# A change to a kernel

A Trainium2 kernel in raw Bass. Each change is traced through the code before it is run; then its result is given, and at the end why.

## The inputs

From the reference program:

~~~python
kernel_name = 'mk_perceiver_d2_seqx_r8_6b68b2'
~~~

The reference program's inputs, by name, type and shape:

~~~text
x: float32 [32, 64, 128]
ctx_768: float32 [32, 128, 96]
mask_BxS2_bf1: bool [32, 128]
L0_xattn_Wq: float32 [128, 1024]
L0_xattn_Wk: float32 [96, 1024]
L0_xattn_Wv: float32 [96, 1024]
L0_xattn_Wo: float32 [1024, 128]
L0_xattn_bo: float32 [128]
L0_attn_A_log: float32 [128, 16]
L0_attn_Dp: float32 [128]
L0_attn_W_xproj: float32 [128, 160]
L0_attn_b_xproj: float32 [160]
L0_attn_W_out: float32 [128, 128]
L0_attn_b_out: float32 [128]
L0_ffn_Wr: float32 [8, 128]
L0_ffn_A: float32 [8, 64, 128]
L0_ffn_Bw: float32 [8, 128, 64]
L1_xattn_Wq: float32 [128, 128]
L1_xattn_Wk: float32 [96, 128]
L1_xattn_Wv: float32 [96, 128]
L1_xattn_Wo: float32 [128, 128]
L1_attn_W: float32 [128, 384]
L1_ffn_q_node_w: float32 [15, 128]
L1_ffn_q_node_b: float32 [15]
L1_ffn_q_w1: float32 [16, 128, 64]
L1_ffn_q_b1: float32 [16, 64]
L1_ffn_q_w2: float32 [16, 64, 128]
L1_ffn_q_b2: float32 [16, 128]
L1_ffn_k_node_w: float32 [15, 128]
L1_ffn_k_node_b: float32 [15]
L1_ffn_k_w1: float32 [16, 128, 64]
L1_ffn_k_b1: float32 [16, 64]
L1_ffn_k_w2: float32 [16, 64, 128]
L1_ffn_k_b2: float32 [16, 128]
L1_ffn_v_node_w: float32 [15, 128]
L1_ffn_v_node_b: float32 [15]
L1_ffn_v_w1: float32 [16, 128, 64]
L1_ffn_v_b1: float32 [16, 64]
L1_ffn_v_w2: float32 [16, 64, 128]
L1_ffn_v_b2: float32 [16, 128]
~~~

## The kernel

This version passes the check below. Parts that the changes do not touch are left out, as marked.

~~~python
from contextlib import ExitStack
import numpy as np
import concourse.bass as bass
from concourse import mybir
F32 = mybir.dt.float32
BF16 = mybir.dt.bfloat16
U8 = mybir.dt.uint8
ALU = mybir.AluOpType
ACT = mybir.ActivationFunctionType
AX = mybir.AxisListType
P = 128
EPS = 1e-5
BIG = 1e30
MASK_NEG = -9000000000000000.0
STOP = 99
def wait(eng, sem, value):
    if isinstance(value, int) and value <= 0:
        return
    eng.wait_ge(sem, value)
def build(nc, A, out):
    B, S, D = 32, 64, 128
    KEYS, CD = 128, 96
    H = 16
    T = B * S // P
    CH = 4
    CT = T // CH
    CW = CT * P
    NS = 16
    E, R = 8, 64
    LV, LW = 16, 64
    NB = LV * LW // P
    NN = 15
    XA_SCALE = (64 ** -0.5, 8 ** -0.5)
    D_SCALE = float(D) ** -0.5
    def own_tiles(k):
        return CT if k == 0 else CT - 1
    def tiles_before(k, c, rest=False):
        return sum((CT - own_tiles(m) if rest else own_tiles(m)) * (CH if m < k else c) for m in range(k + 1))
    with ExitStack() as ctx:
        def sb(name, shape, dt=F32):
            return ctx.enter_context(nc.sbuf_tensor(name, shape, dt))
        def sem(name):
            return ctx.enter_context(nc.semaphore(name))
        bank = [ctx.enter_context(nc.psum_tensor(f"bank{n}", [P, 1024], F32)) for n in range(4)]
        def ps(n):
            return bank[n // 2][:, 512 * (n % 2):512 * (n % 2) + 512]
# ... lines 47 to 62 left out
        M = sb("M", [P, H, CD])
        N = sb("N", [CD, H, P])
        hmask = sb("hmask", [P, H])
        pool = sb("pool", [P, 17920])
        def at(o, shape, parts=P, dt=F32):
            n = int(np.prod(shape))
            words = n * (2 if dt is BF16 else 4) // 4
            v = pool[0:parts, o:o + words]
            if dt is not F32:
                v = v.bitcast(dt)
            if len(shape) == 2:
                v = v.rearrange("p (a b) -> p a b", b=shape[1])
            elif len(shape) == 3:
                v = v.rearrange("p (a b c) -> p a b c", b=shape[1], c=shape[2])
            return v
        qmT = [at(2048 * n, (2, H, S)) for n in range(2)]
        OT = [at(4096 + 2048 * n, (H, P), CD) for n in range(2)]
        prob = [at(8192 + 1024 * n, (8, KEYS)) for n in range(2)]
        PT = [at(10240 + 1024 * n, (8, P)) for n in range(2)]
# ... lines 82 to 96 left out
        wqT = at(8192, (H, P), 64)
        wkT = at(10240, (H, CD), 64)
        wvT = at(11776, (H, CD), 64)
        wo = at(13312, (H, P), 64)
        wx = sb("wx", [P, 160])
        wout = sb("wout", [P, P])
        bx = sb("bx", [P, 1])
        bbc = sb("bbc", [32, 1])
        alog = sb("alog", [P, NS])
        amin = sb("amin", [P, NS])
        dp = sb("dp", [P, 1])
        ddp = sb("ddp", [P, P])
        delta = at(0, (2048,))
        du = at(2048, (2048,))
        abar = [at(4096 + 2048 * n, (2048,)) for n in range(2)]
        bxs = [at(8192 + 512 * n, (512,)) for n in range(2)]
        hs = [at(9216 + 512 * n, (512,)) for n in range(2)]
        hc = [at(10240 + 512 * n, (512,)) for n in range(2)]
        tmp = [at(11264 + 512 * n, (512,)) for n in range(4)]
        yT = at(13312, (2048,))
        bcs = at(15360, (2048,), 96, BF16)
        bcf = at(16384, (512,), 32)
        bcr = at(16896, (512,), 32)
        bselb = sb("bselb", [96, 32, P], BF16)
        wrT = sb("wrT", [P, E])
        aT = at(0, (E * R // P, P))
        bw = at(512, (E * R // P, D))
        midT = [at(1024 + 2048 * n, (4, CW)) for n in range(2)]
        lg = sb("lg", [B, E])
        gt = sb("gt", [B, E, E])
        eq = sb("eq", [B, E, E])
        tri = sb("tri", [B, E, E])
        rank = sb("rank", [B, E])
        lmx = sb("lmx", [B, 2])
        gate = sb("gate", [B, E])
        gT = sb("gT", [E, B])
        esel = sb("esel", [E, 4, P])
        gx = sb("gx", [P, 4, B])
# ... lines 135 to 165 left out
        def S_(name):
            if name not in names:
                names[name] = sem(name)
            return names[name]
        phases = [0] * 5
        def end_phase(eng, k):
            phases[k] += 1
            eng.drain().then_inc(s_phase, 1)
            eng.wait_ge(s_phase, 5 * phases[k])
        def pt_bank(layer, hh):
            return ps(6 if layer and hh else 4)
# ... lines 177 to 203 left out
                def load(b, n):
                    if layer == 0:
                        src = A["ctx"][:, bass.ds(b, 1), :].rearrange("p a c -> p (a c)")
                        sp.dma_start(cx[:, n, :], src).then_inc(cx_in[n], 16)
                    else:
                        sp.dma_start(cxT[:, n, :], A["ctxT"][:, bass.ds(b * KEYS, KEYS)]).then_inc(cx_in[n], 16)
# ... lines 210 to 217 left out
            def stop():
                sp.wait_ge(ld["scan"], 112); sp.wait_ge(ld["tree"], 320); sp.wait_ge(ld["l1x"], 64); sp.wait_ge(ld["moe"], 16)
                sp.dma_start(out, x[:]).then_inc(s_out, 16)
                sp.wait_ge(s_out, 16)
# ... lines 222 to 240 left out
        def _(g):
# ... lines 242 to 279 left out
            def layernorm(k):
                g.wait_ge(S_("ln_r"), k + 1)
                for c in range(CH):
                    g.wait_ge(S_("ln_ev"), CH * k + c + 1)
                    for m in range(own_tiles(k), CT):
                        t = CT * c + m
                        g.tensor_scalar(xn[:, c % 2, m, :], x[:, t, :], mean[:, t:t + 1], rstd[:, t:t + 1],
                                        ALU.subtract, ALU.mult).then_inc(S_("ln_xng"), 1)
            def normalise(layer):
                recip, done = S_(f"xa_recip{layer}"), S_(f"xa_prob{layer}")
                g.sem_inc(done, 2)
                with g.Fori(0, T) as t:
                    for u in range(2):
                        g.wait_ge(recip, 2 * t + u + 1)
                        g.tensor_tensor(prob[u], prob[u], rs[:, u, :, None].broadcast_to([P, 8, KEYS]),
                                        ALU.mult).then_inc(done, 1)
            phases[1] += 1
            g.wait_ge(s_phase, 5)
            normalise(0)
            end_phase(g, 1)
            if STOP == 0: return
            layernorm(1)
            for n in range(NS):
                g.wait_ge(S_("sc_abar0"), n + 1)
                g.memset(abar[n % 2][:, 0:2048:S], 0.0).then_inc(S_("sc_abar"), 1)
            end_phase(g, 1)
            if STOP == 1: return
            layernorm(2)
            end_phase(g, 1)
            if STOP == 2: return
            layernorm(3)
            normalise(1)
            end_phase(g, 1)
            if STOP == 3: return
            layernorm(4)
            g.memset(pd, 0.0).then_inc(S_("pd_zero"), 1)
            g.memset(keep, 1.0).then_inc(S_("g3"), 1)
            g.wait_ge(S_("g3"), 1)
            for u in range(2):
                ku = keep[64 * u:64 * u + 64, :]
# ... lines 320 to 328 left out
        def _(pe):
            def norm_transposes(k):
                if k == 0:
                    pe.wait_ge(S_("consts"), 4)
                for c in range(CH):
                    pe.wait_ge(S_("ln_ev"), CH * k + c + 1)
                    for m in range(CT):
                        if m < own_tiles(k):
                            pe.wait_ge(S_("ln_xn"), tiles_before(k, c) + m + 1)
                        else:
                            pe.wait_ge(S_("ln_xng"), tiles_before(k, c, rest=True) + m - own_tiles(k) + 1)
                        tr = pe.transpose(ps(c % 2)[:, P * m:P * m + P], xn[:, c % 2, m, :], ident[:])
                    tr.then_inc(S_("ln_tr"), 1)
            def turns(layer, tb, u, hh):
                if tb is None:
                    return
                b = 2 * tb + u
                if hh == 0:
                    pe.wait_ge(S_(f"xa_prob{layer}"), b + 3)
                pe.wait_ge(S_(f"xa_ptev{layer}"), 2 * b + hh + 1)
                for j in range(4):
                    mm = pe.transpose(pt_bank(layer, hh)[:, P * j:P * j + P], prob[u][:, 4 * hh + j, :], ident[:])
                mm.then_inc(S_(f"xa_pt{layer}"), 1)
# ... lines 352 to 368 left out
                    def queries(c):
                        if tq is None:
                            return
                        wait(pe, q_out, 4 * tq + c)
                        for h in range(4):
                            mm = pe.matmul(ps(6)[0:CD, P * h:P * h + P], M[:, 4 * c + h, :],
                                           xnT[:, bass.ds(tq * P, P)], start=True, stop=True)
                        mm.then_inc(S_("xa_q0"), 1)
# ... lines 377 to 389 left out
                    def values(u, hh):
                        if tb is None:
                            return
                        b = 2 * tb + u
                        slot = 2 * (1 - f) + u
                        if hh == 0:
                            pe.wait_ge(cx_in[slot], 16 * group[0] + 16)
                        pe.wait_ge(S_("xa_ptev0"), 2 * b + hh + 2)
                        pe.wait_ge(S_("xa_oev0"), 2 * b + hh + 1)
                        pe.matmul(ps(5)[0:CD, :], cx[:, slot, :], PT[u][:, 4 * hh:4 * hh + 4, :],
                                  start=True, stop=True).then_inc(S_("xa_o0"), 1)
                    def project():
                        if tb is None:
                            return
                        pe.wait_ge(S_("xa_add0"), tb + 1)
                        pe.wait_ge(S_("xa_oev0"), 4 * tb + 4)
                        pe.matmul(ps(7)[:, 0:P], ones[:], rows[:, 0:P], start=True, stop=False)
                        for h in range(H):
                            if h == H // 2:
                                pe.wait_ge(S_("xa_oev0"), 4 * tb + 5)
                            mm = pe.matmul(ps(7)[:, 0:P], OT[1 - f][:, h, :], N[:, h, :], start=False, stop=(h == H - 1))
                        mm.then_inc(S_("xa_y0"), 1)
# ... lines 412 to 431 left out
            def xattn1():
                pe.wait_ge(ld["l1x"], 16 * 4)
                for c in range(8):
                    if c >= 2:
                        pe.wait_ge(S_("xa_kev"), c - 1)
                    pe.matmul(ps(6 + c % 2), wk1[:], ctxT[:, CW * c:CW * c + CW], start=True, stop=True).then_inc(S_("xa_k"), 1)
                pe.wait_ge(S_("xa_kev"), 8)
                pe.wait_ge(S_("xa_mask"), 1)
# ... lines 440 to 443 left out
                    def queries():
                        if tq is None:
                            return
                        wait(pe, S_("xa_add1"), tq - 1)
                        wait(pe, S_("xa_qev1"), tq)
                        pe.matmul(ps(7)[:, P:2 * P], wq1[:], xnT[:, bass.ds(tq * P, P)], start=True, stop=True).then_inc(S_("xa_q1"), 1)
# ... lines 450 to 463 left out
                    def project_values(u):
                        if tb is None:
                            return
                        slot = 2 * (1 - f) + u
                        pe.wait_ge(cx_in[slot], 16 * (B // 4) + 16 * group[0] + 16)
                        pe.wait_ge(S_("xa_oev1"), 2 * tb + u + 1)
                        pe.matmul(ps(5)[:, 0:P], cxT[:, slot, :], wv1[:], start=True, stop=True).then_inc(S_("xa_v1"), 1)
                    def values(u):
                        if tb is None:
                            return
                        b = 2 * tb + u
                        pe.wait_ge(S_("xa_vev1"), b + 1)
                        pe.wait_ge(S_("xa_ptev1"), 2 * b + 4)
                        for g in range(4):
                            mm = pe.matmul(ps(5)[32 * g:32 * g + 32, 0:4 * S], vs[:, u, 32 * g:32 * g + 32],
                                           PT[u][:, 2 * g:2 * g + 2, :], start=True, stop=True)
                        mm.then_inc(S_("xa_o1"), 1)
                    def project():
                        if tb is None:
                            return
                        pe.wait_ge(S_("xa_add1"), tb + 1)
                        pe.wait_ge(S_("xa_oev1"), 2 * tb + 3)
                        if tq is not None:
                            pe.wait_ge(S_("xa_qev1"), tq + 1)
                        for m in range(4):
                            mm = pe.matmul(ps(7)[:, 0:P], Om[1 - f][:, m, :], wo1[:], start=(m == 0), stop=(m == 3))
                        mm.then_inc(S_("xa_y1"), 1)
# ... lines 491 to 510 left out
            end_phase(pe, 2)
            if STOP == -1: return
            xattn0()
            end_phase(pe, 2)
            if STOP == 0: return
            norm_transposes(1)
            pe.wait_ge(ld["scan"], 16 * 7)
            pe.wait_ge(S_("ln_ev"), 2 * CH + 2)
            pe.wait_ge(S_("ddp"), 1)
            for c in range(CH):
                xc = xnT[:, CW * c:CW * c + CW]
                if c >= 2:
                    pe.wait_ge(S_("sc_d0"), c - 1)
                pe.matmul(ps(c % 2), wx[:, 0:D], xc, start=True, stop=True).then_inc(S_("sc_dp"), 1)
                if c >= 2:
                    pe.wait_ge(S_("sc_bcf"), c - 1)
                pe.matmul(ps(2 + c % 2)[0:32, :], wx[:, D:D + 32], xc, start=True, stop=True).then_inc(S_("sc_bc"), 1)
                pe.matmul(ps(4 + c), ddp[:], xc, start=True, stop=False)
            pe.wait_ge(S_("sc_split"), CH)
            pe.wait_ge(S_("g1"), 10)
            pe.wait_ge(S_("sc_delta"), CH)
            for k in range(4 * NS):
                n, c = divmod(k, 4)
                if k >= 2:
                    pe.wait_ge(S_("sc_bx"), k - 1)
                pe.matmul(ps(k % 2), bselb[:, n, :], bcs[:, CW * c:CW * c + CW], start=True, stop=True).then_inc(S_("sc_b"), 1)
                if k >= 2:
                    pe.wait_ge(S_("sc_hc"), k - 1)
                pe.matmul(ps(2 + k % 2), bselb[:, 16 + n, :], bcs[:, CW * c:CW * c + CW], start=True, stop=True).then_inc(S_("sc_c"), 1)
                if k >= 2:
                    pe.matmul(ps(4 + (k - 2) % 4), ident[:], hc[k % 2], start=False, stop=(k - 2) // 4 == NS - 1).then_inc(S_("sc_acc"), 1)
            for k in range(4 * NS, 4 * NS + 2):
                pe.wait_ge(S_("sc_hc"), k - 1)
                pe.matmul(ps(4 + (k - 2) % 4), ident[:], hc[k % 2], start=False, stop=True).then_inc(S_("sc_acc"), 1)
            for c in range(CH):
                pe.wait_ge(S_("sc_yT"), c + 1)
                for t in range(CT * c, CT * c + CT):
                    o = ps(c)[:, P * (t % CT):P * (t % CT) + P]
                    pe.matmul(o, ones[:], rows[:, P:2 * P], start=True, stop=False)
                    mm = pe.matmul(o, yT[:, P * t:P * t + P], wout[:], start=False, stop=True)
# ... lines 551 to 563 left out
            for c in range(CH):
                for k in range(4):
                    n = 4 * c + k
                    if n >= 2:
                        pe.wait_ge(S_("me_mev"), n - 1)
                    pe.matmul(ps(n % 2), aT[:, k, :], xnT[:, CW * c:CW * c + CW], start=True, stop=True).then_inc(S_("me_m"), 1)
                pe.wait_ge(S_("me_mev"), 4 * c + 4)
                for t in range(CT):
# ... lines 572 to 626 left out
            for c in range(CH):
                pe.matmul(ps(2 + c)[0:96, :], nw[:], xnT[:, CW * c:CW * c + CW], start=True, stop=True).then_inc(S_("tr_sc"), 1)
            for c in range(CH):
                pe.wait_ge(S_("tr_dec"), c + 1)
                pe.matmul(ps(2 + c)[0:96, :], pathb[:], decb[c % 2][:], start=True, stop=True).then_inc(S_("tr_z"), 1)
            pe.wait_ge(S_("tr_sel"), 2 * CH)
            def hidden(g2):
                c, w = divmod(g2, 3)
                r = slice(32 * w, 32 * w + LV)
                for k in range(NB):
                    n = NB * g2 + k
                    if n >= 4:
                        pe.wait_ge(S_("lf_h0" if n % 2 == 0 else "lf_h1"), (n - 4) // 2 + 1)
                    pe.matmul(ps(n % 4), lselb[r, k, :], seln[r, CW * c:CW * c + CW], start=True, stop=False)
                    pe.matmul(ps(n % 4), w1[:, w, P * k:P * k + P], xnT[:, CW * c:CW * c + CW], start=False,
                              stop=True).then_inc(S_("lf_pre"), 1)
# ... lines 643 to 675 left out
        def _(dve):
            def statistics(t):
                tile = bass.ds(t, 1)
                dve.bn_stats(st6[:, tile, :].rearrange("p a b -> p (a b)"),
                             x[:, tile, :].rearrange("p a b -> p (a b)")).then_inc(S_("ln_st"), 1)
            def add_chunk(c, y):
                xt = x[:, CT * c:CT * c + CT, :].rearrange("p a b -> p (a b)")
                dve.tensor_tensor(xt, y, xt, ALU.add).then_inc(S_("x_add"), 1)
                adds[0] += 1
                dve.wait_ge(S_("x_add"), adds[0])
                for t in range(CT * c, CT * c + CT):
                    statistics(t)
            adds = [0]
            def layernorm(k):
                me, ve, mo, vo = (st6[:, :, n] for n in (1, 2, 4, 5))
                dve.wait_ge(S_("ln_st"), T * (k + 1))
                dve.tensor_tensor(lnv[:, 0], me, mo, ALU.subtract).then_inc(S_("ln_a"), 1)
                dve.tensor_tensor(lnv[:, 1], ve, vo, ALU.add).then_inc(S_("ln_a"), 1)
                dve.tensor_tensor(lnv[:, 2], me, mo, ALU.add).then_inc(S_("ln_a"), 1)
                dve.wait_ge(S_("ln_a"), 5 * k + 3)
                dve.tensor_tensor(lnv[:, 0], lnv[:, 0], lnv[:, 0], ALU.mult).then_inc(S_("ln_a"), 1)
                dve.tensor_scalar(mean[:], lnv[:, 2], 0.5, None, ALU.mult).then_inc(S_("ln_a"), 1)
                dve.wait_ge(S_("ln_a"), 5 * k + 5)
                dve.scalar_tensor_tensor(out=lnv[:, 1], in0=lnv[:, 1], scalar=4.0 / D, in1=lnv[:, 0],
                                         op0=ALU.mult, op1=ALU.add).then_inc(S_("ln_mv"), 1)
                dve.wait_ge(S_("ln_std"), k + 1)
                dve.reciprocal(rstd[:], std[:]).then_inc(S_("ln_r"), 1)
                dve.wait_ge(S_("ln_r"), k + 1)
                for c in range(CH):
                    dve.wait_ge(S_("ln_ev"), CH * k + c + 1)
                    for m in range(own_tiles(k)):
                        t = CT * c + m
                        dve.tensor_scalar(xn[:, c % 2, m, :], x[:, t, :], mean[:, t:t + 1], rstd[:, t:t + 1],
                                          ALU.subtract, ALU.mult).then_inc(S_("ln_xn"), 1)
            def xattn(layer):
                n_q, n_o = ((4, 2), (1, 1))[layer]
                def sl(name):
                    return S_(f"xa_{name}{layer}")
                if layer == 0:
                    for c in range(4):
                        dve.wait_ge(S_("xa_m"), c + 1)
                        dve.tensor_scalar(M[:, 4 * c:4 * c + 4, :], ps(c)[:, 0:4 * CD].rearrange("p (a b) -> p a b", b=CD),
                                          XA_SCALE[0], None, ALU.mult).then_inc(S_("xa_w"), 1)
                        dve.wait_ge(S_("xa_n"), c + 1)
                        dve.tensor_copy(N[:, 4 * c:4 * c + 4, :],
                                        ps(4 + c)[0:CD, :].rearrange("p (a b) -> p a b", b=P)).then_inc(S_("xa_w"), 1)
                else:
                    dve.wait_ge(S_("hmask"), 1)
                    dve.tensor_reduce(gmask[:], hmask[:].rearrange("p (g m) -> p m g", m=4), AX.X, ALU.add).then_inc(S_("gmask"), 1)
                    dve.wait_ge(S_("gmask"), 1)
                    dve.tensor_scalar(hmask[:], hmask[:], XA_SCALE[1], None, ALU.mult).then_inc(S_("gmask"), 1)
                    dve.wait_ge(ld["msk"], 16)
                    dve.tensor_scalar(mrow, msk8, -1.0, BIG, ALU.add, ALU.mult).then_inc(S_("xa_mask"), 1)
                    for c in range(0, 8):
                        dve.wait_ge(S_("xa_k"), c + 1)
                        dve.tensor_copy(kTx[:, CW * c:CW * c + CW], ps(6 + c % 2)).then_inc(S_("xa_kev"), 1)
                    dve.wait_ge(S_("gmask"), 2)
                dve.sem_inc(sl("oev"), 1)
                dve.sem_inc(sl("add"), 1)
                def body(tq, ta, tb, f):
                    def queries(c):
                        if tq is None or c >= n_q:
                            return
                        dve.wait_ge(sl("q"), n_q * tq + c + 1)
                        wait(dve, sl("sc"), 2 * tq - 2)
                        if layer == 0:
                            dve.tensor_copy(qmT[1 - f][0:CD, :, 4 * c:4 * c + 4, :].rearrange("p u h t -> p h u t"),
                                            ps(6)[0:CD, :].rearrange("p (h u t) -> p h u t", u=2, t=S)).then_inc(sl("qev"), 1)
                        else:
                            q = ps(7)[:, P:2 * P].rearrange("p (u t) -> p u t", t=S)
                            dve.tensor_tensor(qmT[1 - f], q[:, :, None, :].broadcast_to([P, 2, H, S]),
                                              hmask[:, None, :, None].broadcast_to([P, 2, H, S]), ALU.mult).then_inc(sl("qev"), 1)
                    def maxima(u):
                        if ta is None:
                            return
                        dve.wait_ge(sl("sc"), 2 * ta + u + 1)
                        dve.tensor_reduce(nmx[:, u, :], bank[u][:, :].rearrange("p (j k) -> p j k", k=KEYS), AX.X, ALU.max,
                                          negate=True).then_inc(sl("mx"), 1)
                    def reciprocals(t, u):
                        if t is None:
                            return
                        dve.wait_ge(sl("exp"), 2 * t + u + 3)
                        dve.wait_ge(sl("prob"), 2 * t + u + 1)
                        dve.reciprocal(rs[:, u, :], sm[:, u, :]).then_inc(sl("recip"), 1)
                    def outputs(u, hh):
# ... lines 761 to 769 left out
                        else:
                            dve.tensor_tensor(Om[1 - f][:, :, 64 * u:64 * u + 64],
                                              ps(5)[:, 0:4 * S].rearrange("p (h t) -> p h t", t=S),
                                              gmask[:, :, None].broadcast_to([P, 4, S]), ALU.mult).then_inc(sl("oev"), 1)
                    def own_values(u):
                        if tb is None or layer == 0:
                            return
                        dve.wait_ge(sl("v"), 2 * tb + u + 1)
                        dve.wait_ge(sl("o"), 2 * tb + u + 1)
                        dve.tensor_copy(vs[:, u, :], ps(5)[:, 0:P]).then_inc(sl("vev"), 1)
                    def add():
                        if tb is None:
                            return
                        dve.wait_ge(sl("y"), tb + 3)
                        xt = x[:, bass.ds(tb, 1), :].rearrange("p a b -> p (a b)")
                        dve.tensor_tensor(xt, ps(7)[:, 0:P], xt, ALU.add).then_inc(sl("add"), 1)
                        dve.wait_ge(sl("add"), tb + 2)
                        statistics(tb)
                    if layer == 0:
# ... lines 789 to 795 left out
                    else:
# ... lines 797 to 804 left out
                        outputs(1, 0)
                    add()
                body(0, None, None, 1)
                body(1, 0, None, 0)
# ... lines 809 to 812 left out
                body(None, None, T - 1, 0)
            for c in range(CH):
                dve.wait_ge(ld[f"x{c}"], 16)
                for t in range(CT * c, CT * c + CT):
                    statistics(t)
            layernorm(0)
            end_phase(dve, 3)
            if STOP == -1: return
            xattn(0)
            end_phase(dve, 3)
            if STOP == 0: return
            layernorm(1)
            dve.wait_ge(ld["scan"], 16 * 7)
            dve.tensor_scalar(ddp[:], ident[:], dp[:, 0:1], None, ALU.mult).then_inc(S_("ddp"), 1)
            dve.wait_ge(S_("ln_ev"), 2 * CH + 2)
            for c in range(CH):
                cc = slice(CW * c, CW * c + CW)
                dve.wait_ge(S_("sc_t"), c + 1)
                dve.tensor_scalar(delta[:, cc], ps(c % 2), bx[:, 0:1], 0.0, ALU.add, ALU.max).then_inc(S_("sc_d0"), 1)
                dve.wait_ge(S_("sc_bc"), c + 1)
                if c:
                    dve.wait_ge(S_("sc_sp"), 5 * c)
                dve.tensor_scalar(bcf, ps(2 + c % 2)[0:32, :], bbc[:, 0:1], None, ALU.add).then_inc(S_("sc_bcf"), 1)
                dve.wait_ge(S_("sc_bcf"), c + 1)
                dve.tensor_copy(bcs[0:32, cc], bcf).then_inc(S_("sc_sp"), 1)
                dve.wait_ge(S_("sc_sp"), 5 * c + 1)
                dve.tensor_tensor(bcr, bcf, bcs[0:32, cc], ALU.subtract).then_inc(S_("sc_sp"), 1)
                dve.wait_ge(S_("sc_sp"), 5 * c + 2)
                dve.tensor_copy(bcs[32:64, cc], bcr).then_inc(S_("sc_sp"), 1)
                dve.wait_ge(S_("sc_sp"), 5 * c + 3)
                dve.tensor_copy(bcf, bcs[32:64, cc]).then_inc(S_("sc_sp"), 1)
                dve.wait_ge(S_("sc_sp"), 5 * c + 4)
                dve.tensor_tensor(bcf, bcr, bcf, ALU.subtract).then_inc(S_("sc_sp"), 1)
                dve.wait_ge(S_("sc_sp"), 5 * c + 5)
                dve.tensor_copy(bcs[64:96, cc], bcf).then_inc(S_("sc_split"), 1)
                dve.wait_ge(S_("sc_split"), c + 1)
            for c in range(CH):
                cc = slice(CW * c, CW * c + CW)
                dve.wait_ge(S_("sc_ln"), c + 1)
                dve.wait_ge(S_("sc_d0"), c + 1)
                dve.tensor_tensor(delta[:, cc], delta[:, cc], tmp[c], ALU.add).then_inc(S_("sc_delta"), 1)
                dve.wait_ge(S_("sc_delta"), c + 1)
                dve.tensor_tensor(du[:, cc], delta[:, cc], xnT[:, cc], ALU.mult).then_inc(S_("sc_du"), 1)
            for k in range(4 * NS + 1):
                n, c = divmod(k, 4)
                if k < 4 * NS:
                    cc = slice(CW * c, CW * c + CW)
                    dve.wait_ge(S_("sc_b"), k + 1)
                    if k == 0:
                        dve.wait_ge(S_("sc_du"), CH)
                    dve.tensor_tensor(bxs[k % 2], ps(k % 2), du[:, cc], ALU.mult).then_inc(S_("sc_bx"), 1)
                if k:
                    m = k - 1
                    dve.wait_ge(S_("sc_c"), m + 1)
                    dve.wait_ge(S_("sc_h"), m + 1)
                    if m >= 2:
                        dve.wait_ge(S_("sc_acc"), m - 1)
                    dve.tensor_tensor(hc[m % 2], ps(2 + m % 2), hs[m % 2], ALU.mult).then_inc(S_("sc_hc"), 1)
                if k < 4 * NS:
                    dve.wait_ge(S_("sc_bx"), k + 1)
                    dve.wait_ge(S_("sc_abar"), n + 1)
                    if k >= 2:
                        dve.wait_ge(S_("sc_hc"), k - 1)
                    dve.tensor_tensor_scan(hs[k % 2], abar[n % 2][:, cc], bxs[k % 2], 0.0, ALU.mult, ALU.add).then_inc(S_("sc_h"), 1)
            for c in range(CH):
                dve.wait_ge(S_("sc_out"), c + 1)
                add_chunk(c, ps(c))
            end_phase(dve, 3)
            if STOP == 1: return
            layernorm(2)
            link = [0]
            def chain(ins):
                ins.then_inc(S_("chain"), 1)
                link[0] += 1
                dve.wait_ge(S_("chain"), link[0])
            dve.wait_ge(S_("me_lg"), 1)
            chain(dve.tensor_copy(lg[:], ps(7)[0:B, 0:E]))
            li = lg[:, :, None].broadcast_to([B, E, E])
            lj = lg[:, None, :].broadcast_to([B, E, E])
            chain(dve.tensor_tensor(eq[:], lj, li, ALU.is_equal))
            dve.wait_ge(S_("g1"), 7)
            chain(dve.tensor_tensor(eq[:], eq[:], tri[:], ALU.mult))
            chain(dve.tensor_tensor(gt[:], lj, li, ALU.is_gt))
            chain(dve.tensor_tensor(gt[:], gt[:], eq[:], ALU.add))
            chain(dve.tensor_reduce(rank[:], gt[:], AX.X, ALU.add))
            chain(dve.tensor_scalar(rank[:], rank[:], 1.5, None, ALU.is_lt))
            chain(dve.tensor_reduce(lmx[:, 0:1], lg[:], AX.X, ALU.max))
            chain(dve.tensor_scalar(lg[:], lg[:], lmx[:, 0:1], None, ALU.subtract))
            dve.sem_inc(S_("me_lsub"), 1)
            dve.wait_ge(S_("me_exp"), 1)
            chain(dve.tensor_tensor(gate[:], gate[:], rank[:], ALU.mult))
            chain(dve.tensor_reduce(lmx[:, 1:2], gate[:], AX.X, ALU.add))
            chain(dve.reciprocal(lmx[:, 1:2], lmx[:, 1:2]))
            dve.tensor_scalar(gate[:], gate[:], lmx[:, 1:2], None, ALU.mult).then_inc(S_("me_gate"), 1)
            dve.wait_ge(S_("me_gT"), 1)
            dve.tensor_copy(gT[:], ps(7)[0:E, 64:64 + B]).then_inc(S_("me_gTs"), 1)
            dve.wait_ge(S_("me_gx"), 1)
            chain(dve.tensor_copy(gx[:], ps(7)[:, 128:128 + 4 * B].rearrange("p (k b) -> p k b", b=B)))
            for c in range(CH):
                for k in range(4):
# ... lines 913 to 916 left out
                    dve.tensor_tensor(midT[c % 2][:, k, :].rearrange("p (b s) -> p b s", s=S),
                                      ps(n % 2).rearrange("p (b s) -> p b s", s=S),
                                      gx[:, k, 8 * c:8 * c + 8, None].broadcast_to([P, 8, S]), ALU.mult).then_inc(S_("me_mev"), 1)
            for c in range(CH):
                dve.wait_ge(S_("me_y"), c + 1)
# ... lines 922 to 928 left out
            def attend(k):
                def chunk(c):
                    return slice(8 * c, 8 * c + 8)
# ... lines 932 to 946 left out
                for u in range(2):
                    r = slice(64 * u, 64 * u + 64)
                    dve.tensor_tensor(pd[r, :, 64 * u:64 * u + 64], sc[r], ars[r, :, None].broadcast_to([64, T, S]),
                                      ALU.mult).then_inc(S_("at_p"), 1)
                for c in range(CH):
                    dve.wait_ge(S_("at_y"), CH * k + c + 1)
                    if k == 0:
                        add_chunk(c, ps(6 + c % 2))
                    else:
                        xt = x[:, CT * c:CT * c + CT, :].rearrange("p a b -> p (a b)")
                        dve.tensor_tensor(xt, ps(6 + c % 2), xt, ALU.add).then_inc(S_("x_add"), 1)
            layernorm(4)
            for c in range(CH):
# ... lines 960 to 967 left out
            for c in range(CH + 1):
# ... lines 969 to 974 left out
                if c:
                    cc = slice(CW * (c - 1), CW * c)
                    dve.wait_ge(S_("tr_z"), c)
                    dve.tensor_scalar(selT[:, cc], ps(1 + c)[0:96, :], rights[:, 0:1], None, ALU.is_equal).then_inc(S_("tr_sel"), 1)
                    dve.tensor_scalar(seln[:, cc], ps(1 + c)[0:96, :], rights[:, 0:1], -BIG, ALU.not_equal,
                                      ALU.mult).then_inc(S_("tr_sel"), 1)
            for g2 in range(3 * CH + 1):
                if g2 < 3 * CH:
# ... lines 983 to 989 left out
                if g2:
# ... lines 991 to 994 left out
                    if w < 2:
                        dve.tensor_copy((qT, kT)[w][:, cc], o).then_inc(S_("lf_oev"), 1)
                    else:
                        dve.tensor_copy(v[:, CT * c:CT * c + CT, :], o.rearrange("p (a b) -> p a b", b=D)).then_inc(S_("lf_oev"), 1)
# ... lines 999 to 1005 left out
        def _(act):
            def layernorm(k):
                if k == 0:
                    act.wait_ge(S_("consts"), 4)
                    act.sem_inc(S_("ln_ev"), 2)
                act.activation(warm[:, k:k + 1], epsc[:, 0:1], ACT.Sqrt)
                act.wait_ge(S_("ln_mv"), k + 1)
                act.activation(std[:], lnv[:, 1], ACT.Sqrt, bias=epsc[:, 0:1], scale=0.25).then_inc(S_("ln_std"), 1)
                if k < 5:
                    act.activation(warm[:, 8 + k:9 + k], epsc[:, 0:1], ACT.Exp)
                for c in range(CH):
                    act.wait_ge(S_("ln_tr"), CH * k + c + 1)
                    act.copy(xnT[:, c * CW:c * CW + CW], ps(c % 2)).then_inc(S_("ln_ev"), 1)
            def xattn(layer):
                def sl(name):
                    return S_(f"xa_{name}{layer}")
                act.sem_inc(sl("ptev"), 1 + layer)
                act.sem_inc(sl("exp"), 2)
                def body(ta, tb):
                    def exponentials(u):
                        if ta is None:
                            return
                        b = 2 * ta + u
                        act.wait_ge(sl("mx"), b + 1)
                        wait(act, sl("pt"), 2 * b - 2)
                        for j in range(8):
                            ex = act.activation(prob[u][:, j, :], bank[u][:, P * j:P * j + P], ACT.Exp,
                                                bias=nmx[:, u, j:j + 1], accum_out=sm[:, u, j:j + 1])
                        ex.then_inc(sl("exp"), 1)
                    def turned(u, hh):
                        if tb is None:
                            return
                        b = 2 * tb + u
                        act.wait_ge(sl("pt"), 2 * b + hh + 1)
                        act.wait_ge(sl("o"), (2 * b + hh + 1) if layer == 0 else b + 1)
                        act.copy(PT[u][:, 4 * hh:4 * hh + 4, :],
                                 pt_bank(layer, hh).rearrange("p (j r) -> p j r", r=P)).then_inc(sl("ptev"), 1)
                    turned(0, 0)
# ... lines 1044 to 1053 left out
                body(None, T - 1)
            layernorm(0)
            end_phase(act, 4)
            if STOP == -1: return
            xattn(0)
            end_phase(act, 4)
            if STOP == 0: return
            layernorm(1)
            act.wait_ge(ld["scan"], 16 * 7)
            act.activation(amin[:], alog[:], ACT.Exp).then_inc(S_("sc_a"), 1)
            act.wait_ge(S_("sc_a"), 1)
            act.mul(amin[:], amin[:], -1.0).then_inc(S_("sc_a"), 1)
            for c in range(CH):
                act.wait_ge(S_("sc_dp"), c + 1)
                act.activation(tmp[c], ps(c % 2), ACT.Abs, bias=bx[:, 0:1]).then_inc(S_("sc_t"), 1)
            for c in range(CH):
                act.wait_ge(S_("sc_t"), CH)
                act.activation(tmp[c], tmp[c], ACT.Exp, scale=-1.0).then_inc(S_("sc_e"), 1)
            for c in range(CH):
                act.wait_ge(S_("sc_e"), c + 1)
                act.activation(tmp[c], tmp[c], ACT.Ln, bias=onec[:, 0:1]).then_inc(S_("sc_ln"), 1)
            act.wait_ge(S_("sc_delta"), CH)
            act.wait_ge(S_("sc_a"), 2)
            for n in range(NS):
                if n >= 2:
                    act.wait_ge(S_("sc_h"), 4 * (n - 1))
                act.activation(abar[n % 2], delta, ACT.Exp, scale=amin[:, n:n + 1]).then_inc(S_("sc_abar0"), 1)
            for c in range(CH):
                act.wait_ge(S_("sc_acc"), 4 * (NS - 1) + c + 1)
                act.copy(yT[:, CW * c:CW * c + CW], ps(4 + c)).then_inc(S_("sc_yT"), 1)
            end_phase(act, 4)
            if STOP == 1: return
            layernorm(2)
            act.wait_ge(S_("me_lsub"), 1)
            act.activation(gate[:], lg[:], ACT.Exp).then_inc(S_("me_exp"), 1)
            end_phase(act, 4)
            if STOP == 2: return
            layernorm(3)
            xattn(1)
            end_phase(act, 4)
            if STOP == 3: return
            def attend(k):
                act.wait_ge(S_("at_sub"), k + 1)
                act.activation(sc, sc, ACT.Exp).then_inc(S_("at_exp"), 1)
                for c in range(CH):
                    act.wait_ge(S_("at_pt"), CH * k + c + 1)
                    act.copy(pdT[:, CT * c:CT * c + CT, :], ps(2 + c).rearrange("p (a b) -> p a b", b=P)).then_inc(S_("at_ptev"), 1)
            layernorm(4)
            for n in range(2 * CH):
                c, w = divmod(n, 2)
                act.wait_ge(S_("sa_q"), n + 1)
                act.copy((qT, kT)[w][:, CW * c:CW * c + CW], ps(n % 2)).then_inc(S_("sa_qk"), 1)
            attend(0)
            end_phase(act, 4)
            if STOP == 4: return
            layernorm(5)
            for c in range(CH):
                for w in range(3):
                    g2 = 3 * c + w
                    for k in range(0, NB, 2):
                        n = NB * g2 + k
                        act.wait_ge(S_("lf_pre"), n + 1)
                        if g2 >= 2:
                            act.wait_ge(S_("lf_o"), g2 - 1)
                        act.activation(hT[g2 % 2][:, k, :], ps(n % 4), ACT.Relu, bias=b1[:, w, k:k + 1]).then_inc(S_("lf_h0"), 1)
            end_phase(act, 4)
            if STOP == 5: return
# ... lines 1121 to 1136 left out
def kernel(**inputs):
    import concourse.bacc as bacc
    from concourse.bass_utils import run_bass_kernel_spmd as run
    def a(name):
        return np.asarray(inputs[name])
    T, B, D = 16, 32, 128
# ... lines 1143 to 1147 left out
    def blocks(m, rows=128):
        return m.reshape(-1, rows, m.shape[-1]).transpose(1, 0, 2)
# ... lines 1150 to 1180 left out
    for name, m in w.items():
        arrays["in_" + name] = m = np.ascontiguousarray(m)
        aps[name] = nc.dram_tensor("in_" + name, m.shape, mybir.dt.from_np(m.dtype), kind="ExternalInput").ap()
    out = nc.dram_tensor("out_0", (128, T, D), F32, kind="ExternalOutput").ap()
# ... lines 1185 to 1188 left out
~~~

## The check

Each version is built for the chip and then run in the instruction-level simulator with its race detector on. The run must end, and the outputs must be finite and agree with the reference within bounds. A version can fail by a data race, a semaphore race, a deadlock, NaN or inf, wrong values, a read of memory that it has not written, or a refusal by the build. The simulator fills memory that was never written with NaN and refuses most reads of bytes that still belong to an earlier tile. The race detector takes semaphore waits and drains, with what follows from them, as order. Queue order serves between TensorE's matmuls and transposes, except in the row-tile case below; on another engine it does not order a compute instruction's write after an earlier compute instruction's read, whatever the distance. It also counts as data races, when nothing orders them, two engines on one PSUM bank and 32-partition quadrant, reads included; two matmuls from different row tiles of one tiling mode into one bank and quadrant; and two Pool instructions in which different Q7 cores both read or both write the same 16 partitions, the cores being counted from each operand's start partition. A wait on an engine's compute instruction covers its earlier compute instructions. Most reads of SBUF or PSUM bytes last written under another tensor's name are refused, padding included.

## Change 1, to the kernel above

~~~diff
--- before.py
+++ after.py
@@ -109,14 +109,15 @@
         delta = at(0, (2048,))
         du = at(2048, (2048,))
         abar = [at(4096 + 2048 * n, (2048,)) for n in range(2)]
-        bxs = [at(8192 + 512 * n, (512,)) for n in range(2)]
         hs = [at(9216 + 512 * n, (512,)) for n in range(2)]
         hc = [at(10240 + 512 * n, (512,)) for n in range(2)]
         tmp = [at(11264 + 512 * n, (512,)) for n in range(4)]
+        bn = [at(o, (512,)) for o in (11264, 11776)]
+        bxs = [at(o, (512,)) for o in (8192, 8704, 12288, 12800)]
         yT = at(13312, (2048,))
         bcs = at(15360, (2048,), 96, BF16)
-        bcf = at(16384, (512,), 32)
-        bcr = at(16896, (512,), 32)
+        bcr = [at(16384 + 512 * n, (512,), 32) for n in range(2)]
+        bcm = [at(17408 + 256 * n, (512,), 32, BF16) for n in range(2)]
         bselb = sb("bselb", [96, 32, P], BF16)
         wrT = sb("wrT", [P, E])
         aT = at(0, (E * R // P, P))
@@ -299,9 +300,27 @@
             end_phase(g, 1)
             if STOP == 0: return
             layernorm(1)
-            for n in range(NS):
-                g.wait_ge(S_("sc_abar0"), n + 1)
-                g.memset(abar[n % 2][:, 0:2048:S], 0.0).then_inc(S_("sc_abar"), 1)
+            for c in range(CH):
+                g.wait_ge(S_("sc_r1"), c + 1)
+                if c >= 2:
+                    g.wait_ge(S_("sc_lo"), c - 1)
+                g.tensor_copy(bcm[c % 2], bcr[c % 2]).then_inc(S_("sc_mid"), 1)
+                g.tensor_copy(bcs[32:64, CW * c:CW * c + CW], bcr[c % 2]).then_inc(S_("sc_mid"), 1)
+            def restart(k):
+                n, c = divmod(k, CH)
+                g.wait_ge(S_("sc_abar0"), k + 1)
+                g.memset(abar[n % 2][:, CW * c:CW * c + CW:S], 0.0).then_inc(S_("sc_abar"), 1)
+            g.wait_ge(S_("sc_du"), CH)
+            for c in range(CH):
+                restart(c)
+            for k in range(CH * NS):
+                c = k % CH
+                g.wait_ge(S_("sc_bn"), k + 1)
+                if k >= 4:
+                    g.wait_ge(S_("sc_h"), k - 3)
+                g.tensor_tensor(bxs[k % 4], bn[k % 2], du[:, CW * c:CW * c + CW], ALU.mult).then_inc(S_("sc_bx"), 1)
+                if k + CH < CH * NS:
+                    restart(k + CH)
             end_phase(g, 1)
             if STOP == 1: return
             layernorm(2)
@@ -523,16 +542,18 @@
                     pe.wait_ge(S_("sc_d0"), c - 1)
                 pe.matmul(ps(c % 2), wx[:, 0:D], xc, start=True, stop=True).then_inc(S_("sc_dp"), 1)
                 if c >= 2:
-                    pe.wait_ge(S_("sc_bcf"), c - 1)
+                    pe.wait_ge(S_("sc_r1"), c - 1)
                 pe.matmul(ps(2 + c % 2)[0:32, :], wx[:, D:D + 32], xc, start=True, stop=True).then_inc(S_("sc_bc"), 1)
                 pe.matmul(ps(4 + c), ddp[:], xc, start=True, stop=False)
-            pe.wait_ge(S_("sc_split"), CH)
+            pe.wait_ge(S_("sc_hi"), CH)
+            pe.wait_ge(S_("sc_mid"), 2 * CH)
+            pe.wait_ge(S_("sc_lo"), CH)
             pe.wait_ge(S_("g1"), 10)
             pe.wait_ge(S_("sc_delta"), CH)
             for k in range(4 * NS):
                 n, c = divmod(k, 4)
                 if k >= 2:
-                    pe.wait_ge(S_("sc_bx"), k - 1)
+                    pe.wait_ge(S_("sc_bn"), k - 1)
                 pe.matmul(ps(k % 2), bselb[:, n, :], bcs[:, CW * c:CW * c + CW], start=True, stop=True).then_inc(S_("sc_b"), 1)
                 if k >= 2:
                     pe.wait_ge(S_("sc_hc"), k - 1)
@@ -825,27 +846,23 @@
             dve.wait_ge(ld["scan"], 16 * 7)
             dve.tensor_scalar(ddp[:], ident[:], dp[:, 0:1], None, ALU.mult).then_inc(S_("ddp"), 1)
             dve.wait_ge(S_("ln_ev"), 2 * CH + 2)
+            def third(c):
+                dve.wait_ge(S_("sc_mid"), 2 * (c + 1))
+                dve.wait_ge(S_("sc_r1"), c + 1)
+                dve.tensor_tensor(bcs[64:96, CW * c:CW * c + CW], bcr[c % 2], bcm[c % 2], ALU.subtract).then_inc(S_("sc_lo"), 1)
             for c in range(CH):
                 cc = slice(CW * c, CW * c + CW)
                 dve.wait_ge(S_("sc_t"), c + 1)
                 dve.tensor_scalar(delta[:, cc], ps(c % 2), bx[:, 0:1], 0.0, ALU.add, ALU.max).then_inc(S_("sc_d0"), 1)
-                dve.wait_ge(S_("sc_bc"), c + 1)
+                dve.wait_ge(S_("sc_hi"), c + 1)
+                if c >= 2:
+                    dve.wait_ge(S_("sc_mid"), 2 * (c - 1))
+                    dve.wait_ge(S_("sc_lo"), c - 1)
+                dve.scalar_tensor_tensor(out=bcr[c % 2], in0=ps(2 + c % 2)[0:32, :], scalar=bbc[:, 0:1],
+                                         in1=bcs[0:32, cc], op0=ALU.add, op1=ALU.subtract).then_inc(S_("sc_r1"), 1)
                 if c:
-                    dve.wait_ge(S_("sc_sp"), 5 * c)
-                dve.tensor_scalar(bcf, ps(2 + c % 2)[0:32, :], bbc[:, 0:1], None, ALU.add).then_inc(S_("sc_bcf"), 1)
-                dve.wait_ge(S_("sc_bcf"), c + 1)
-                dve.tensor_copy(bcs[0:32, cc], bcf).then_inc(S_("sc_sp"), 1)
-                dve.wait_ge(S_("sc_sp"), 5 * c + 1)
-                dve.tensor_tensor(bcr, bcf, bcs[0:32, cc], ALU.subtract).then_inc(S_("sc_sp"), 1)
-                dve.wait_ge(S_("sc_sp"), 5 * c + 2)
-                dve.tensor_copy(bcs[32:64, cc], bcr).then_inc(S_("sc_sp"), 1)
-                dve.wait_ge(S_("sc_sp"), 5 * c + 3)
-                dve.tensor_copy(bcf, bcs[32:64, cc]).then_inc(S_("sc_sp"), 1)
-                dve.wait_ge(S_("sc_sp"), 5 * c + 4)
-                dve.tensor_tensor(bcf, bcr, bcf, ALU.subtract).then_inc(S_("sc_sp"), 1)
-                dve.wait_ge(S_("sc_sp"), 5 * c + 5)
-                dve.tensor_copy(bcs[64:96, cc], bcf).then_inc(S_("sc_split"), 1)
-                dve.wait_ge(S_("sc_split"), c + 1)
+                    third(c - 1)
+            third(CH - 1)
             for c in range(CH):
                 cc = slice(CW * c, CW * c + CW)
                 dve.wait_ge(S_("sc_ln"), c + 1)
@@ -853,14 +870,15 @@
                 dve.tensor_tensor(delta[:, cc], delta[:, cc], tmp[c], ALU.add).then_inc(S_("sc_delta"), 1)
                 dve.wait_ge(S_("sc_delta"), c + 1)
                 dve.tensor_tensor(du[:, cc], delta[:, cc], xnT[:, cc], ALU.mult).then_inc(S_("sc_du"), 1)
-            for k in range(4 * NS + 1):
-                n, c = divmod(k, 4)
-                if k < 4 * NS:
-                    cc = slice(CW * c, CW * c + CW)
-                    dve.wait_ge(S_("sc_b"), k + 1)
-                    if k == 0:
-                        dve.wait_ge(S_("sc_du"), CH)
-                    dve.tensor_tensor(bxs[k % 2], ps(k % 2), du[:, cc], ALU.mult).then_inc(S_("sc_bx"), 1)
+            for k in range(CH * NS + 1):
+                n, c = divmod(k, CH)
+                if k < CH * NS:
+                    dve.wait_ge(S_("sc_bx"), k + 1)
+                    dve.wait_ge(S_("sc_abar"), k + 1)
+                    if k >= 2:
+                        dve.wait_ge(S_("sc_hc"), k - 1)
+                    dve.tensor_tensor_scan(hs[k % 2], abar[n % 2][:, CW * c:CW * c + CW], bxs[k % 4], 0.0, ALU.mult,
+                                           ALU.add).then_inc(S_("sc_h"), 1)
                 if k:
                     m = k - 1
                     dve.wait_ge(S_("sc_c"), m + 1)
@@ -868,12 +886,6 @@
                     if m >= 2:
                         dve.wait_ge(S_("sc_acc"), m - 1)
                     dve.tensor_tensor(hc[m % 2], ps(2 + m % 2), hs[m % 2], ALU.mult).then_inc(S_("sc_hc"), 1)
-                if k < 4 * NS:
-                    dve.wait_ge(S_("sc_bx"), k + 1)
-                    dve.wait_ge(S_("sc_abar"), n + 1)
-                    if k >= 2:
-                        dve.wait_ge(S_("sc_hc"), k - 1)
-                    dve.tensor_tensor_scan(hs[k % 2], abar[n % 2][:, cc], bxs[k % 2], 0.0, ALU.mult, ALU.add).then_inc(S_("sc_h"), 1)
             for c in range(CH):
                 dve.wait_ge(S_("sc_out"), c + 1)
                 add_chunk(c, ps(c))
@@ -1066,18 +1078,32 @@
             for c in range(CH):
                 act.wait_ge(S_("sc_dp"), c + 1)
                 act.activation(tmp[c], ps(c % 2), ACT.Abs, bias=bx[:, 0:1]).then_inc(S_("sc_t"), 1)
+                act.wait_ge(S_("sc_bc"), c + 1)
+                act.activation(bcs[0:32, CW * c:CW * c + CW], ps(2 + c % 2)[0:32, :], ACT.Identity,
+                               bias=bbc[:, 0:1]).then_inc(S_("sc_hi"), 1)
             for c in range(CH):
                 act.wait_ge(S_("sc_t"), CH)
                 act.activation(tmp[c], tmp[c], ACT.Exp, scale=-1.0).then_inc(S_("sc_e"), 1)
             for c in range(CH):
                 act.wait_ge(S_("sc_e"), c + 1)
                 act.activation(tmp[c], tmp[c], ACT.Ln, bias=onec[:, 0:1]).then_inc(S_("sc_ln"), 1)
-            act.wait_ge(S_("sc_delta"), CH)
+            def decay(k):
+                n, c = divmod(k, CH)
+                cc = slice(CW * c, CW * c + CW)
+                if k >= 2 * CH:
+                    act.wait_ge(S_("sc_h"), k - 2 * CH + 1)
+                act.activation(abar[n % 2][:, cc], delta[:, cc], ACT.Exp, scale=amin[:, n:n + 1]).then_inc(S_("sc_abar0"), 1)
             act.wait_ge(S_("sc_a"), 2)
-            for n in range(NS):
-                if n >= 2:
-                    act.wait_ge(S_("sc_h"), 4 * (n - 1))
-                act.activation(abar[n % 2], delta, ACT.Exp, scale=amin[:, n:n + 1]).then_inc(S_("sc_abar0"), 1)
+            for c in range(CH):
+                act.wait_ge(S_("sc_delta"), c + 1)
+                decay(c)
+            for k in range(CH * NS):
+                act.wait_ge(S_("sc_b"), k + 1)
+                if k >= 2:
+                    act.wait_ge(S_("sc_bx"), k - 1)
+                act.copy(bn[k % 2], ps(k % 2)).then_inc(S_("sc_bn"), 1)
+                if k + CH < CH * NS:
+                    decay(k + CH)
             for c in range(CH):
                 act.wait_ge(S_("sc_acc"), 4 * (NS - 1) + c + 1)
                 act.copy(yT[:, CW * c:CW * c + CW], ps(4 + c)).then_inc(S_("sc_yT"), 1)
~~~

### Trace

1. The hunks in order.
 - Layout: `bn` at words 11264 and 11776. `bxs` becomes four slots at 8192, 8704, 12288, 12800. `bcf` goes, `bcr` gets two slots at 16384 and 16896, and `bcm` (bf16) sits at 17408 and 17664.
 - Pool: two copies per chunk on `sc_mid`, `restart` per chunk on `sc_abar`, and the product into `bxs[k % 4]` on `sc_bx`.
 - TensorE: waits move to `sc_r1`, `sc_hi`, `sc_mid`, `sc_lo`, `sc_bn`.
 - VectorE: `scalar_tensor_tensor` into `bcr`, then `third`; the scan is moved ahead of the `hc` product.
 - ScalarE: an Identity into `bcs[0:32]`, `decay` per chunk, and a copy of banks 0 and 1 into `bn`.

2. Do the slots collide? `bxs[0:2]` covers 8192–9216, `hs` 9216–10240, `hc` 10240–11264, `bn` 11264–12288, `bxs[2:4]` 12288–13312, `yT` from 13312. `bcs` is 2048 bf16 = 1024 words, ending at 16384. `bcr` ends at 17408 and `bcm` (256 words each) at 17920, exactly the pool's width. The only live overlap is with `tmp`: `bn` is tmp[0] and tmp[1], and `bxs[2]`, `bxs[3]` are tmp[2] and tmp[3].

3. Is `tmp` dead when it is overwritten? VectorE reads `tmp[c]` in the add that increments `sc_delta`. ScalarE waits `sc_delta` for 1 to 4 before its first `bn` copy. Pool waits `sc_du` at CH before any `bxs` write, and VectorE issues each `sc_du` product after `dve.wait_ge(S_("sc_delta"), c + 1)`. ScalarE's Ln writes are ordered through `sc_ln`. Both overlays are clear.

4. The split, chunk 0. TensorE writes bank 0 (`sc_dp` 1) and bank 2 (`sc_bc` 1). ScalarE does Abs (`sc_t` 1), then Identity on bank 2 (`sc_hi` 1). VectorE reads bank 0 after `sc_t` 1 and bank 2 after `sc_hi` 1. Can ScalarE and VectorE be on one bank together? ScalarE's next pair is banks 1 and 3; its return to bank 2 needs `sc_bc` 3, which TensorE gives only after `sc_r1` 1. Bank 0 returns only after `sc_d0` 1. No collision there.

5. Chunks 1 to 3 and slot reuse. VectorE at c=2 rewrites `bcr[0]` after `sc_mid` 2 (both Pool reads of chunk 0) and `sc_lo` 1 (`third(0)`, issued at c=1). Pool at c=2 rewrites `bcm[0]` after `sc_lo` 1. At c=3 the values are `sc_mid` 4 and `sc_lo` 2, from chunk 1. `third(3)` waits `sc_mid` 8, the last increment of 2*4. No wait points forward: `third(c-1)` needs Pool's chunk c-1, which needs only `sc_r1` c and an older `sc_lo`.

6. Are the operands legal and the values right? `scalar_tensor_tensor` has one PSUM input, an SBUF pointer scalar `bbc` and an SBUF bf16 `in1`, all from partition 0. The Trainium skill's VectorE pages convert each stream to fp32, and its PSUM page allows at most one tensor input from PSUM. The result is (psum + bias) − hi. Mid is rounded twice by the same Pool copy, so `bcm` equals `bcs[32:64]`, and `bcr - bcm` rounded is the third piece. Pool touches no PSUM anywhere in the new code, since ScalarE makes `bn` first. `bbc` is loaded for ScalarE by its wait on `ld["scan"]` at 112.

7. Do Pool's cores clash? The copy into `bcs[32:64]` starts at partition 32, so cores 0 and 1 write partitions 32–63, which cores 2 and 3 write in 128-partition operations. Before it stand the `xn` writes of `layernorm(1)`: `sc_r1` descends from `sc_hi`, `sc_bc`, `xnT`, `ln_tr` and `ln_xng`, so they are complete. After it stands `restart(0)`, behind `sc_du` 4. VectorE issued that after `third(3)`, which waited `sc_mid` 8. Both sides are ordered, and the two copies themselves read and write with the same cores.

8. TensorE's entry to the long loop: `sc_hi` 4, `sc_mid` 8 and `sc_lo` 4 cover all three bands of `bcs`. `sc_lo` 4 also covers VectorE's last reads of banks 2 and 3, and `sc_delta` 4 its reads of banks 0 and 1. The ScalarE reads came before those.

9. The long loop, k=0. ScalarE has done `decay(0..3)`. TensorE gives `sc_b` 1, ScalarE `bn[0]` (`sc_bn` 1), Pool `bxs[0]` (`sc_bx` 1). VectorE scans with `sc_bx` 1 and `sc_abar` 1. Pool's `restart(4)` waits `sc_abar0` 5, given by `decay(4)` just after the copy. The chain starts.

10. Middle trip, k=10. TensorE rewrites bank 0 after `sc_bn` 9, which is copy 8. ScalarE rewrites `bn[0]` after `sc_bx` 9, product 8. Pool rewrites `bxs[2]` after `sc_h` 7, scan 6, the last reader. ScalarE then runs `decay(14)`: n=3, c=2, `abar[1]`, waiting `sc_h` 14−8+1 = 7, scan 6, whose n was 1 and c 2. That scan had waited `sc_abar` 7, so Pool's memset of the same columns is also older. VectorE writes `hs[0]` after `sc_hc` 9, product 8. Every reuse matches its reader.

11. Does moving the scan ahead of the product break `hs` or `hc`? Iteration k writes `hs[k % 2]` and then reads `hs[(k-1) % 2]` after `sc_h` k. `hc[m % 2]` is rewritten after `sc_acc` m−1, accumulation m−2. Bank `2 + m % 2` is read after `sc_c` m+1, and TensorE rewrites it only after `sc_hc`. These remain paired.

12. Could the loop lock? Product k needs copy k and scan k−4. Copy k needs matmul k and product k−2. Matmul k sits behind `sc_bn` k−1 and, through iteration k−1, `sc_hc` k−2, which is VectorE's product k−3. `decay(k+4)` needs scan k−4. VectorE's product m needs accumulation m−2, issued in TensorE's iteration m after `sc_hc` m−1. All edges go to earlier trips or to an earlier stage of the same trip.

13. Last trips. `decay` and `restart` each total 4 + 60 = 64, matching `sc_abar` 64 at k=63. At k=64 VectorE handles m=63 and waits `sc_acc` 62; TensorE's loop gives k=2..63, 62 increments. The two tail accumulations make 64, and `yT` waits 61 to 64.

14. Are the restart columns the same? `CW*c : CW*c+CW : S` gives 8 columns per chunk starting at multiples of 64, together the old `0:2048:S`. Each scan starts at such a column with initial 0.0. `du` is read only by Pool now, behind `sc_du` 4, so the removed VectorE wait went with its reader. `delta` for chunk c is read after `sc_delta` c+1.

15. Leftovers: the printed lines have no remaining wait on `sc_split`, `sc_sp` or `sc_bcf`. Five names arrive and three leave, a small growth in semaphores; the total cannot be formed because declarations are left out. Each new semaphore has one incrementing engine.

16. Weighing: no fault was found. The riskiest new accesses are the `tmp` overlays, closed by `g.wait_ge(S_("sc_du"), CH)` and ScalarE's `sc_delta` waits, and the shifted Pool copy, closed by `third`'s wait on `sc_mid`. The forecast is that the version passes, with slight doubt left to the unprinted lines.

Verdict before the run: it passes the check (chance of passing: 90 in 100).

### Result

The version passed the check.

## Why change 1 passed

A near version failed with a data race:

~~~text
RaceCondition: Single-core race (core 0)
WRITE(pool) without proper synchronization with prior op READ(pool) which is DVE instruction #296, but this WRITE is only synchronized with DVE instructions through #293.
Prior Instruction I-3617 : DVE TensorTensor wait:S[sc_r1]>=1 out=[dt.bfloat16@pool_set+2324480:[[35840, 32], [1, 512]]] in=[dt.float32@pool_set+16384:[[17920, 32], [1, 512]], dt.bfloat16@pool_set+34816:[[35840, 32], [1, 512]]] op=AluOpType.subtract  update:S[sc_lo]++1
[cut]
~~~

From that version to this one:

~~~diff
--- before.py
+++ after.py
@@ -858,4 +858,5 @@
                 if c >= 2:
                     dve.wait_ge(S_("sc_mid"), 2 * (c - 1))
+                    dve.wait_ge(S_("sc_lo"), c - 1)
                 dve.scalar_tensor_tensor(out=bcr[c % 2], in0=ps(2 + c % 2)[0:32, :], scalar=bbc[:, 0:1],
                                          in1=bcs[0:32, cc], op0=ALU.add, op1=ALU.subtract).then_inc(S_("sc_r1"), 1)
~~~

The easiest break is VectorE's reuse of the two `bcr` slots. `third(0)` reads `bcr[0]`, and the `scalar_tensor_tensor` of c=2 writes it again on the same engine. Under the stated check, queue order on VectorE does not order a write after an earlier read. `dve.wait_ge(S_("sc_mid"), 2 * (c - 1))` covers only Pool's two reads of that slot. `sc_hi` 3 leads back through TensorE to `sc_r1` 1, not to `third(0)`. Only `dve.wait_ge(S_("sc_lo"), c - 1)`, which is `sc_lo` 1 at c=2, covers that read. It cannot lock, because `third(0)` is issued in trip c=1.

The near version differs by that line alone. Its message names the reader: a DVE subtract waiting `sc_r1` 1, reading `pool` at float32 offset 16384 (`bcr[0]`) and bf16 offset 34816 (`bcm[0]`, 2 × 17408), and updating `sc_lo`. Its output offset 2324480 is 64 × 35840 + 2 × 15360, `bcs[64:96]` of chunk 0, so it is `third(0)`. The cut message does not print the writer; it is likely the c=2 `scalar_tensor_tensor`, covered only through DVE #293 while the reader is #296. The rule comes from the stated check and the message.

On a chip. No chip run of this version is shown, and a pass in the simulator leaves that open.

The trace in hindsight. The forecast was right. Step 5 decided it: it gives `bcr[0]` rewritten after `sc_mid` 2 and `sc_lo` 1, with `third(0)` issued at c=1, which is the pair that raced in the near version. Step 16 ranked the `tmp` overlays and the shifted Pool copy as riskiest and left this reuse out, though step 5 had closed it. Recounted: 64 `decay` and 64 `restart` calls, 62 accumulations plus 2 in the tail, the pool's end at 17920, five semaphore names added and three gone. The pass settles, for the simulator, the doubt that step 15 left about the unprinted semaphore total and that step 16 left about unprinted lines.

To carry over. When a chain of VectorE steps is turned into a two-slot pipeline shared with Pool, list every reader of each slot, the writer's own engine included, and find a wait that covers each before the rewrite. A wait on Pool's reads does not cover VectorE's own later read.
